# A change to a kernel

A Trainium2 kernel in Tile for eight cores. Each change is traced through the code before it is run; then its result is given, and at the end why.

## The inputs

The reference program's inputs, by name, type and shape, before any split over the cores:

~~~text
L0_attn_hidden_states: bfloat16 [4, 1024, 256]
L0_attn_queries: bfloat16 [4, 64, 256]
L0_attn_combiners: bfloat16 [4, 256, 64]
L0_ffn_W1: bfloat16 [8, 256, 1024]
L0_ffn_b1: bfloat16 [8, 1024]
L0_ffn_W2: bfloat16 [8, 1024, 256]
L0_ffn_b2: bfloat16 [8, 256]
L0_ffn_Wr: bfloat16 [256, 8]
L0_ffn_br: bfloat16 [8]
L0_c: bfloat16 [4, 256]
L0_wmod: bfloat16 [256, 1536]
L1_attn_w0: bfloat16 [256, 1024]
L1_attn_w1: bfloat16 [1024, 256]
L1_attn_w2: bfloat16 [256, 1024]
L1_ffn_router_w: bfloat16 [8, 256]
L1_ffn_expert_weights: bfloat16 [8, 256, 256]
L1_c: bfloat16 [4, 256]
L1_wmod: bfloat16 [256, 1536]
~~~

## The kernel

This version passes the check below. Parts that the changes do not touch are left out, as marked.

~~~python
import concourse.bass as bass
from concourse import mybir
from concourse.libnrt import get_dma_mask_from_physical, logical_to_physical_core_id
BF = mybir.dt.bfloat16
F32 = mybir.dt.float32
ALU = mybir.AluOpType
ACT = mybir.ActivationFunctionType
AX = mybir.AxisListType
GROUPS = [list(range(8))]
CAP = 56
def input_shard_spec():
    b = ("core_a", "core_b")
    return {
        "L0_attn_hidden_states": (b, None, None),
        "L0_c": (b, None),
        "L1_c": (b, None),
    }
def kernel(tc, ins, outs):
    nc = tc.nc
    with tc.sbuf_pool(name="flag", bufs=1) as fp:
        ok = fp.tile([128, 1], mybir.dt.int32, name="ok")
        with tc.sbuf_pool(name="cst", bufs=1) as cp, tc.sbuf_pool(name="wk", bufs=2) as wk, tc.psum_pool(
# ... lines 23 to 32 left out
def _emit(tc, nc, ins, outs, cp, wk, pp, ok):
    V, S, T, P, SY = nc.vector, nc.scalar, nc.tensor, nc.gpsimd, nc.sync
    def ct(shape, dt, name, tag=None):
        return cp.tile(shape, dt, name=name, tag=tag or name)
    def wt(shape, dt, name, bufs=2):
        return wk.tile(shape, dt, name=name, bufs=bufs)
    PS = {"w": 3, "y": 1, "acc": 2, "sm": 2}
    def ps(tag, shape, dt=F32):
        return pp.tile(shape, dt, name=f"ps_{tag}", tag=tag, bufs=PS[tag])
    def bc(ap, dims, shape):
        for d in dims:
            ap = ap.unsqueeze(d)
        return ap.to_broadcast(shape)
    x_in = ins["L0_attn_hidden_states"]
    pid = SY.partition_id()
    own = (pid % 2) * 512
    x_all = ct([128, 8, 256], BF, "x_all")
    SY.dma_start(x_all[:, 0:4, :], x_in[0, bass.ds(own, 512), :].rearrange("(n p) f -> p n f", p=128))
    SY.dma_start(x_all[:, 4:8, :], x_in[0, bass.ds(512 - own, 512), :].rearrange("(n p) f -> p n f", p=128))
    c_row = ct([4, 128], BF, "c_row")
    S.dma_start(c_row[0:2, :], ins["L0_c"][:, :].rearrange("o (k p) -> (o k) p", p=128))
# ... lines 54 to 62 left out
    SY.dma_start(wmod[0][:, :, 768:1536], wm0[:, :, 768:1536])
    wr0 = ct([128, 2, 8], BF, "wr0")
    SY.dma_start(wr0[:], ins["L0_ffn_Wr"][:, :].rearrange("(k p) e -> p k e", p=128))
    br0 = ct([1, 8], BF, "br0")
    SY.dma_start(br0[:], ins["L0_ffn_br"][:].rearrange("(o e) -> o e", o=1))
    b1r = ct([64, 128], BF, "b1r")
    SY.dma_start(b1r[:], ins["L0_ffn_b1"][:, :].rearrange("e (f p) -> (e f) p", p=128))
    b2 = ct([8, 256], BF, "b2")
    SY.dma_start(b2[:], ins["L0_ffn_b2"][:, :])
    rw1 = ct([8, 256], BF, "rw1")
    SY.dma_start(rw1[:], ins["L1_ffn_router_w"][:, :])
# ... lines 74 to 89 left out
    EW = ct([128, 2, 8, 256], BF, "EW")
    for k in range(2):
        SY.dma_start(EW[:, k], ins["L1_ffn_expert_weights"][:, k * 128 : (k + 1) * 128, :].rearrange("e p d -> p e d"))
    ones = ct([128, 128], BF, "ones")
    V.memset(ones[:], 1.0)
    scr = ct([128, 2], F32, "scr")
    S.activation(scr[:, 0:1], ones[:, 0:1], ACT.Silu)
    onesf = ct([128, 128], F32, "onesf")
    V.memset(onesf[:], 1.0)
    ident = ct([128, 128], BF, "ident")
    P.affine_select(out=ident[:], in_=ones[:], compare_op=ALU.is_equal, fill=0.0, base=0, pattern=[[-1, 128]], channel_multiplier=1)
    mhalf = ct([128, 4], F32, "mhalf")
    P.memset(mhalf[:], -0.5)
# ... lines 103 to 110 left out
    def late_consts():
        P.iota(iota_i[:], pattern=[[1, 64]], base=0, channel_multiplier=0)
        P.tensor_copy(iota8[:], iota_i[:, 0:8])
        P.tensor_scalar(iotas[:], iota_i[:], 1.0, None, op0=ALU.add)
        P.memset(iotas[:, CAP:64], -1.0)
        P.affine_select(out=triu[:], in_=ones[:], compare_op=ALU.is_ge, fill=0.0, base=0, pattern=[[1, 128]], channel_multiplier=-1)
    def later_consts():
        P.tensor_scalar(nident[:], ident[:], -1.0, None, op0=ALU.mult)
        P.memset(PT[:], 1.0)
        P.memset(sel[:], 1.0)
        P.affine_select(out=sel[:], in_=sel[:], compare_op=ALU.is_equal, fill=0.0, base=0, pattern=[[-1, 8], [0, 128]], channel_multiplier=1)
# ... lines 122 to 127 left out
    PT = ct([128, 8], F32, "PT")
# ... lines 129 to 136 left out
    cs = ct([128, 4], BF, "cs")
    col = [ct([128, 6, 2], F32, f"col{L}") for L in range(2)]
    gbc = [ct([128, 2, 256], F32, f"gbc{L}") for L in range(2)]
    QT = ct([128, 2, 256], BF, "QT")
    QD = ct([128, 2, 256], BF, "QD")
# ... lines 142 to 157 left out
    def mods_mm(L, v0, tag):
        pc = ps(tag, [128, 3, 2])
        for v_ in range(3):
            for ch in range(2):
                o = (v0 + v_) * 256 + ch * 128
                for k in range(2):
                    T.matmul(pc[:, v_, ch : ch + 1], wmod[L][:, k, o : o + 128], cs[:, 2 * L + k : 2 * L + k + 1], start=k == 0, stop=k == 1)
        return pc
    def mods_col(L, v0, pc):
        c = col[L]
        V.tensor_copy(c[:, v0 : v0 + 3, :], pc[:])
        V.tensor_scalar(c[:, v0 + 1, :], c[:, v0 + 1, :], 1.0, None, op0=ALU.add)
        g = c[:, v0 + 2, :]
        sg = wt([128, 2], F32, "sg")
        ab = wt([128, 2], F32, "ab")
        V.tensor_scalar(sg[:], g, 0.0, 2.0, op0=ALU.is_ge, op1=ALU.mult)
        V.scalar_tensor_tensor(ab[:], g, -1.0, g, op0=ALU.mult, op1=ALU.max)
        V.tensor_scalar(ab[:], ab[:], 0.25, None, op0=ALU.max)
        V.scalar_tensor_tensor(g, sg[:], -1.0, ab[:], op0=ALU.add, op1=ALU.mult)
    def gate_diag(L, v0):
        dg = wt([128, 2, 128], F32, "dg")
        for ch in range(2):
            P.tensor_scalar(dg[:, ch, :], ident[:], col[L][:, v0 + 2, ch : ch + 1], None, op0=ALU.mult)
        return dg
    def gate_bc(dg, lhs, dst, tag):
        pg = ps(tag, [128, 256])
        T.matmul(pg[:], lhs[:], dg[:].rearrange("p a b -> p (a b)"), start=True, stop=True)
        S.copy(dst, pg[:])
    def stats(i, src):
        V.bn_stats(st[:, i, :], src)
    def lnorm1(i, eng):
        dst, src = xn[:, i, :, 0:128], x_all[:, i, :].rearrange("p (c f) -> p c f", c=2)
        if eng == "s":
            S.activation(dst, src, ACT.Identity, bias=nma[:, i : i + 1], scale=ra[:, i : i + 1])
        else:
            V.tensor_scalar(dst, src, ra[:, i : i + 1], nma[:, i : i + 1], op0=ALU.mult, op1=ALU.add)
    pst = ps("sm", [128, 4], BF)
    T.transpose(pst[:], c_row[:], ident[0:4, 0:4])
    S.activation(cs[:], pst[:], ACT.Silu)
    for g in range(2):
        gs = slice(4 * g, 4 * g + 4)
        for i in range(4 * g, 4 * g + 4):
            V.bn_stats(st[:, i, :], x_all[:, i, :])
        for i in range(4 * g, 4 * g + 4):
            V.bn_aggr(mv[:, i, :], st[:, i, :])
        V.tensor_scalar(ve[:, gs], mv[:, gs, 1], 1e-5, None, op0=ALU.add)
        P.tensor_tensor(ra[:, gs], ve[:, gs], mhalf[:], op=ALU.pow)
    pc = mods_mm(0, 0, "y")
    pq = []
    for kc in range(2):
        p_ = ps("w", [128, 2, 128], BF)
        for ac in range(2):
            T.transpose(p_[:, ac, :], q_sb[:, ac, kc * 128 : (kc + 1) * 128], ident[:])
        S.copy(QT[:, kc, :], p_[:].rearrange("p a b -> p (a b)"))
    V.scalar_tensor_tensor(nma[:, 0:4], mv[:, 0:4, 0], -1.0, ra[:, 0:4], op0=ALU.mult, op1=ALU.mult)
    lnorm1(0, "v")
    lnorm1(1, "s")
    lnorm1(2, "v")
    mods_col(0, 0, pc)
    sa0, D0 = col[0][:, 0, :], col[0][:, 1, :]
    for kc in range(2):
        P.tensor_scalar(sab[:, kc, :], bdm[:], sa0[:, kc : kc + 1], None, op0=ALU.mult)
    for kc in range(2):
        P.tensor_scalar(Qs[:, kc, :], QT[:, kc, :], sa0[:, kc : kc + 1], None, op0=ALU.mult)
    late_consts()
    lnorm1(3, "s")
    V.scalar_tensor_tensor(nma[:, 4:8], mv[:, 4:8, 0], -1.0, ra[:, 4:8], op0=ALU.mult, op1=ALU.mult)
    lnorm1(4, "v")
    lnorm1(5, "v")
    lnorm1(6, "s")
    lnorm1(7, "v")
    for kc in range(2):
        V.tensor_scalar(cmD[:, kc, :], cmb[:, kc].rearrange("p a h -> p (a h)"), D0[:, kc : kc + 1], None, op0=ALU.mult)
    for ch in range(2):
        V.tensor_scalar(QD[:, ch, :], QT[:, ch, :], D0[:, ch : ch + 1], None, op0=ALU.mult)
    V.tensor_scalar(Ssa[:], sa0, 1024.0, None, op0=ALU.mult)
    gs = [ps("w", [128, 129]) for _ in range(2)]
    pts = [ps("acc", [128, 512], BF) for _ in range(2)]
    for i in (0, 2, 1, 3, 4, 5, 7, 6):
        for ch in range(2):
            T.matmul(gs[ch][:], xn[:, i, ch, 0:128], xn[:, i, ch, 0:129], start=i == 0, stop=i == 6)
            if i < 4:
                T.transpose(pts[ch][:, i * 128 : (i + 1) * 128], xn[:, i, ch, 0:128], ident[:])
    S.activation(hT[:, 1, :], pts[1][:], ACT.Identity, bias=sa0[:, 1:2], scale=D0[:, 1:2])
    for ch in range(2):
        S.copy(scol[:, ch : ch + 1], gs[ch][:, 128:129])
        V.tensor_tensor(Gb[:, ch, :], gs[ch][:, 0:128], bdm[:], op=ALU.mult)
        S.activation(sbd[:, ch, :], bdm[:], ACT.Copy, scale=scol[:, ch : ch + 1])
    for ch in range(2):
        V.scalar_tensor_tensor(v[:, ch : ch + 1], scol[:, ch : ch + 1], D0[:, ch : ch + 1], Ssa[:, ch : ch + 1], op0=ALU.mult, op1=ALU.add)
    pP1 = ps("w", [128, 2, 256])
    pP2 = ps("y", [128, 2, 256])
    pr1 = ps("sm", [128, 2, 256])
    for ch in range(2):
        T.matmul(pr1[:, ch, :], sab[:, ch, :], cmb[:, ch].rearrange("p a h -> p (a h)"), start=True, stop=True)
    for ch in range(2):
        T.matmul(pP1[:, ch, :], Gb[:, ch, :], cmD[:, ch, :], start=True, stop=True)
    for ch in range(2):
        T.matmul(pP2[:, ch, :], sbd[:, ch, :], cmD[:, ch, :], start=True, stop=True)
    pc = mods_mm(0, 3, "sm")
    S.copy(r1[:], pr1[:])
    dg = wt([128, 2, 128], F32, "dg")
    for ch in range(2):
        S.activation(dg[:, ch, :], ident[:], ACT.Copy, scale=col[0][:, 2, ch : ch + 1])
    V.tensor_copy(P1[:], pP1[:])
    for ch in range(2):
        V.tensor_scalar(Qv[:, ch, :], QT[:, ch, :], v[:, ch : ch + 1], None, op0=ALU.mult)
    gate_bc(dg, bdf, gm[:], "w")
    V.tensor_copy(P2[:], pP2[:])
    V.tensor_scalar(hT[:, 0, :], pts[0][:], D0[:, 0:1], sa0[:, 0:1], op0=ALU.mult, op1=ALU.add)
    sb0, Db0 = col[0][:, 3, :], col[0][:, 4, :]
    Wrm = ct([128, 2, 8], BF, "Wrm")
    sbb = ct([128, 2, 128], BF, "sbb")
    mods_col(0, 3, pc)
    dgb = gate_diag(0, 3)
    pas = [ps("acc", [128, 512]) for _ in range(2)]
    for h in range(2):
        T.matmul(pas[h][:], ident[:], x_all[:, 2 * h : 2 * h + 2, :].rearrange("p n f -> p (n f)"), start=True, stop=False, skip_group_check=True)
    pms = []
    for pr_ in range(2):
        pm = ps("w", [128, 128])
        pms.append(pm)
        sl = slice(pr_ * 128, (pr_ + 1) * 128)
        n = 0
        for l_, r_ in ((QD, P1), (Qs, P2), (Qv, r1)):
            for ch in range(2):
                T.matmul(pm[:], l_[:, ch, sl], r_[:, ch, sl], start=n == 0, stop=n == 5)
                n += 1
        V.tensor_tensor(Mb[:, pr_, :], pm[:], gm[:, sl], op=ALU.mult)
    for i in range(4):
        dst = pas[i // 2][:, (i % 2) * 256 : (i % 2) * 256 + 256]
        for ch in range(2):
            T.matmul(dst[:, ch * 128 : (ch + 1) * 128], hT[:, ch, i * 128 : (i + 1) * 128], Mb[:, ch, :], start=False, stop=True, skip_group_check=True)
    for k in range(2):
        V.tensor_scalar(sbb[:, k, :], ones[:], sb0[:, k : k + 1], None, op0=ALU.mult)
        V.tensor_scalar(Wrm[:, k, :], wr0[:, k, :], Db0[:, k : k + 1], None, op0=ALU.mult)
    def warm(n, tag):
        pd = ps(tag, [128, 512])
        for _ in range(n):
            T.matmul(pd[:], ident[:], x_warm, start=True, stop=True)
    x_warm = x_all[:, 0:2, :].rearrange("p n f -> p (n f)")
    def ln_stats(srcs, key):
        st_ = wt([128, 2, 6], F32, "st" + key)
        mv_ = wt([128, 2, 2], F32, "mv" + key)
        return st_, mv_
    def ln_rs(mv_, key):
        ve_ = wt([128, 2], F32, "ve" + key)
        V.tensor_scalar(ve_[:], mv_[:, :, 1], 1e-5, None, op0=ALU.add)
        r_ = wt([128, 2], F32, "r" + key)
        P.tensor_tensor(r_[:], ve_[:], mhalf[:, 0:2], op=ALU.pow)
        return r_
    def ln_apply(srcs, mv_, r_, xdst, key):
        nm = wt([128, 2], F32, "nm" + key)
        V.scalar_tensor_tensor(nm[:], mv_[:, :, 0], -1.0, r_[:], op0=ALU.mult, op1=ALU.mult)
        V.tensor_scalar(xdst[:, 0, :], srcs[0], r_[:, 0:1], nm[:, 0:1], op0=ALU.mult, op1=ALU.add)
        S.activation(xdst[:, 1, :], srcs[1], ACT.Identity, bias=nm[:, 1:2], scale=r_[:, 1:2])
    def ln_pre(srcs, key):
        st_, mv_ = ln_stats(srcs, key)
        for i in range(2):
            V.bn_stats(st_[:, i, :], srcs[i])
        for i in range(2):
            V.bn_aggr(mv_[:, i, :], st_[:, i, :])
        return mv_, ln_rs(mv_, key)
    def tr_half(xsrc):
        pts_ = []
        for ch in range(2):
            pt = ps("sm", [128, 256], BF)
            for t in range(2):
                T.transpose(pt[:, t * 128 : (t + 1) * 128], xsrc[:, t, ch * 128 : (ch + 1) * 128], ident[:])
            pts_.append(pt)
        return pts_
    def mod_half(pt, hT_, D, s):
        V.tensor_scalar(hT_[:, 0, :], pt[0][:], D[:, 0:1], s[:, 0:1], op0=ALU.mult, op1=ALU.add)
        S.activation(hT_[:, 1, :], pt[1][:], ACT.Identity, bias=s[:, 1:2], scale=D[:, 1:2])
    def top2(lg, name):
        mx = wt([128, 2, 8], F32, "mx" + name)
        ix = wt([128, 2, 8], mybir.dt.uint32, "ix" + name)
        for i in range(2):
            V.max(mx[:, i, :], lg[:, i, :])
        for i in range(2):
            V.max_index(ix[:, i, :], mx[:, i, :], lg[:, i, :])
        oh = wt([128, 2, 2, 8], F32, "oh" + name)
        V.tensor_tensor(oh[:], bc(iota8[:], [1, 1], [128, 2, 2, 8]), bc(ix[:, :, 0:2], [3], [128, 2, 2, 8]), op=ALU.is_equal)
        return mx, [oh[:, :, 0, :], oh[:, :, 1, :]]
    gb0 = gbc[0][:, 1, :]
    brb = ct([128, 8], F32, "brb")
    b1T = ct([128, 64], F32, "b1T")
    b2g = ct([8, 256], BF, "b2g")
    hidb = [ct([128, 8, 2, 64], BF, f"hid{i}") for i in range(3)]
    mxc = ct([128, 2], F32, "mxc")
    xh1 = [ct([128, 2, 256], BF, f"xn1_{h}") for h in range(2)]
    pass_src = [[pas[h][:, t * 256 : t * 256 + 256] for t in range(2)] for h in range(2)]
    moe_in = [None, None]
    pbr = ps("sm", [128, 8])
    for k in range(2):
        T.matmul(pbr[:], sbb[:, k, :], wr0[:, k, :], start=k == 0, stop=False)
    T.matmul(pbr[:], ones[0:1, :], br0[:], start=False, stop=True)
    pb1 = ps("sm", [128, 64], BF)
    T.transpose(pb1[:], b1r[:], ident[0:64, 0:64])
    pgb = ps("y", [128, 256])
    T.matmul(pgb[:], onesf[:], dgb[:].rearrange("p a b -> p (a b)"), start=True, stop=True)
    warm(6, "w")
    lna = [ln_pre(pass_src[0], "b"), None]
    S.copy(x1[:, 0:2, :].rearrange("p n f -> p (n f)"), pas[0][:])
    lna[1] = ln_pre(pass_src[1], "b")
    ln_apply([x1[:, 0, :], x1[:, 1, :]], *lna[0], xh1[0], "b")
    V.tensor_copy(brb[:], pbr[:])
    S.copy(gb0, pgb[:])
    for hb in hidb:
        P.memset(hb[:, :, :, CAP:64], 0.0)
    P.tensor_tensor(b2g[:], b2[:], gb0[0:8, :], op=ALU.mult)
    def prep0(h):
        xh = xh1[h]
        wtag = "sm" if h else "w"
        pt = tr_half(xh)
        xT = wt([128, 2, 256], BF, "xT", bufs=1)
        V.tensor_copy(xT[:, 0, :], pt[0][:])
        S.copy(xT[:, 1, :], pt[1][:])
        yield
        pl = ps("sm", [128, 2, 8])
        for t in range(2):
            for k in range(2):
                T.matmul(pl[:, t, :], xT[:, k, t * 128 : (t + 1) * 128], Wrm[:, k, :], start=k == 0, stop=k == 1)
        yield
        lg = wt([128, 2, 8], F32, "lg")
        V.tensor_tensor(lg[:], pl[:], bc(brb[:], [1], [128, 2, 8]), op=ALU.add)
        mx, oh = top2(lg, "0")
        mask = wt([128, 2, 8], BF, "mask")
        V.tensor_tensor(mask[:], oh[0], oh[1], op=ALU.add)
        if h:
            yield
        pcu = ps("sm", [128, 2, 8])
        T.matmul(pcu[:], triu[:], mask[:], start=True, stop=True)
        d = wt([128, 2], F32, "d")
        V.tensor_tensor(d[:], mx[:, :, 1], mx[:, :, 0], op=ALU.subtract)
        S.activation(d[:], d[:], ACT.Tanh, scale=0.5)
        yield
        cm = ct([128, 2, 8], F32, f"cm{h}")
        V.tensor_tensor(cm[:], pcu[:], mask[:], op=ALU.mult)
        Sm = ct([128, 8, 2, 64], BF, f"Sm{h}")
        for t in range(2):
            V.tensor_tensor(Sm[:, :, t, :], bc(iotas[:], [1], [128, 8, 64]), bc(cm[:, t, :], [2], [128, 8, 64]), op=ALU.is_equal)
            if h:
                yield
        xs = ct([128, 2, 8, 2, CAP], BF, f"xs{h}")
        for t in range(2):
            for ch in range(2):
                px = ps("y" if h == 0 and t == 1 and ch == 1 else wtag, [128, 8, CAP])
                T.matmul(px[:], xh[:, t, ch * 128 : (ch + 1) * 128], Sm[:, :, t, 0:CAP], start=True, stop=True)
                if ch == 0:
                    V.tensor_scalar(xs[:, ch, :, t, :], px[:], Db0[:, ch : ch + 1], sb0[:, ch : ch + 1], op0=ALU.mult, op1=ALU.add)
                else:
                    S.activation(xs[:, ch, :, t, :], px[:], ACT.Identity, bias=sb0[:, ch : ch + 1], scale=Db0[:, ch : ch + 1])
                if h:
                    yield
        moe_in[h] = [xs, None, None]
        if h == 0:
            yield
        w = wt([128, 2, 2], F32, "w12")
        V.tensor_scalar(w[:, :, 0], d[:], -0.5, 0.5, op0=ALU.mult, op1=ALU.add)
        V.tensor_scalar(w[:, :, 1], d[:], 0.5, 0.5, op0=ALU.mult, op1=ALU.add)
        ws = wt([128, 2, 8], F32, "ws")
        wst = wt([128, 2, 8], F32, "wst")
        V.tensor_tensor(ws[:], oh[0], w[:, :, 0:1].to_broadcast([128, 2, 8]), op=ALU.mult)
        V.tensor_tensor(wst[:], oh[1], w[:, :, 1:2].to_broadcast([128, 2, 8]), op=ALU.mult)
        wb = wt([128, 2, 8], BF, "wb")
        V.tensor_tensor(wb[:], ws[:], wst[:], op=ALU.add)
        yield
        Sw = wt([128, 8, 2, 64], BF, "Sw", bufs=1)
        for t in range(2):
            P.tensor_tensor(Sw[:, :, t, :], Sm[:, :, t, :], bc(wb[:, t, :], [2], [128, 8, 64]), op=ALU.mult)
        V.tensor_reduce(mxc[:, h : h + 1], cm[:], op=ALU.max, axis=AX.XY)
        yield
        pw = ps("sm", [8, 256], BF)
        for t in range(2):
            T.transpose(pw[:, t * 128 : (t + 1) * 128], wb[:, t, :], ident[:])
        wT = ct([8, 256], BF, f"wT{h}")
        V.tensor_copy(wT[:], pw[:])
        yield
        if h:
            yield
        pC = ps("sm", [128, 8, 128], BF)
        C = ct([128, 8, 128], BF, f"C{h}")
        for e in range(8):
            T.transpose(pC[:, e, :], Sw[:, e].rearrange("p t s -> p (t s)"), ident[:])
        S.copy(C[:], pC[:])
        moe_in[h] = [xs, C, wT]
    x2 = ct([128, 4, 256], F32, "x2")
    cnt = [0]
    def up(h, e):
# ... lines 448 to 450 left out
        for fg in range(2):
# ... lines 452 to 456 left out
            for f4 in range(4):
# ... lines 458 to 461 left out
                else:
                    V.tensor_scalar(hid[:, f, :, 0:CAP], pw[:, f4], bias, 0.0, op0=ALU.add, op1=ALU.max)
        return hid
    def down(h, e, hid):
        py = ps("y", [128, 256])
        for f in range(8):
            T.matmul(py[:], hid[:, f].rearrange("p t s -> p (t s)"), W2[e][:, f, :], start=f == 0, stop=f == 7)
        yb = wt([128, 256], BF, "yb", bufs=6)
        V.tensor_tensor(yb[:], py[:], gb0, op=ALU.mult)
        return yb
    accs = {}
    def comb(h, e, yb):
        xs, C, wT = moe_in[h]
        if e == 0:
            accs[h] = [ps("acc", [128, 256]) for _ in range(2)]
            for t in range(2):
                T.matmul(accs[h][t][:], wT[:, t * 128 : (t + 1) * 128], b2g[:], start=True, stop=False, skip_group_check=True)
        for t in range(2):
            sl = slice(t * 64, t * 64 + 64)
            T.matmul(accs[h][t][:], C[sl, e, :], yb[sl, :], start=False, stop=e == 7, skip_group_check=True)
        if e == 7:
            for t in range(2):
                V.tensor_tensor(x2[:, 2 * h + t, :], accs[h][t][:], x1[:, 2 * h + t, :], op=ALU.add)
    sa1, D1, sb1, Db1 = (col[1][:, q, :] for q in (0, 1, 3, 4))
    ga1, gb1 = gbc[1][:, 0, :], gbc[1][:, 1, :]
    aw1g = ct([128, 8, 256], BF, "aw1g", tag="x_all")
    rwT = ct([128, 2, 8], BF, "rwT")
    def setup1():
        pa_ = mods_mm(1, 0, "sm")
        pb_ = mods_mm(1, 3, "sm")
        yield
        mods_col(1, 0, pa_)
        mods_col(1, 3, pb_)
        d0 = gate_diag(1, 0)
        d1 = gate_diag(1, 3)
        yield
        yield
        yield
        gate_bc(d0, onesf, ga1, "sm")
        yield
        gate_bc(d1, onesf, gb1, "sm")
        yield
        prw = ps("sm", [128, 2, 8], BF)
        for k in range(2):
            T.transpose(prw[:, k, :], rw1[:, k * 128 : (k + 1) * 128], ident[0:8, 0:8])
        V.tensor_copy(rwT[:], prw[:])
    def pool_fold():
        for f in range(8):
            P.tensor_tensor(aw1g[:, f], aw1[:, f], ga1, op=ALU.mult)
            if f % 2:
                yield
        for e in range(8):
            for k in range(2):
                P.tensor_tensor(EW[:, k, e], EW[:, k, e], gb1, op=ALU.mult)
            yield
    h3T = [ct([128, 2, 256], BF, f"h3T{h}") for h in range(2)]
    xn2 = [ct([128, 2, 256], BF, f"xn2_{h}") for h in range(2)]
    def prep1(h):
        src = [x2[:, 2 * h, :], x2[:, 2 * h + 1, :]]
        l = ln_pre(src, "c")
        yield
        ln_apply(src, *l, xn2[h], "c")
        yield
        if h == 0:
            yield
        mod_half(tr_half(xn2[h]), h3T[h], D1, sa1)
    z0, z2 = [None, None], [None, None]
    la = ct([128, 4], F32, "la")
    def zphase(h):
        z0[h] = ct([128, 8, 256], BF, f"z0_{h}", tag=f"W2_{3 * h}")
        z2[h] = ct([128, 8, 256], BF, f"z2_{h}", tag=f"W2_{3 * h + 1}")
        hd = ct([128, 8, 256], BF, f"hd_{h}", tag=f"W2_{3 * h + 2}")
        for fg in range(4):
            p0, p2 = ps("w", [128, 2, 256]), ps("w" if fg % 2 else "y", [128, 2, 256])
            for pz_, w in ((p0, aw0), (p2, aw2)):
                for q in range(2):
                    f = 2 * fg + q
                    for k in range(2):
                        T.matmul(pz_[:, q, :], w[:, k, f * 128 : (f + 1) * 128], h3T[h][:, k, :], start=k == 0, stop=k == 1)
            fs = slice(2 * fg, 2 * fg + 2)
            s = wt([128, 2, 256], BF, "s", bufs=2)
            S.activation(s[:], p0[:], ACT.Silu)
            V.tensor_copy(z2[h][:, fs, :], p2[:])
            V.tensor_tensor(hd[:, fs, :], s[:], z2[h][:, fs, :], op=ALU.mult)
            S.copy(z0[h][:, fs, :], p0[:])
            yield
        po = ps("acc", [128, 2, 256])
        for ch in range(2):
            T.matmul(po[:, ch, :], nident[:], h3T[h][:, ch, :], start=True, stop=False, skip_group_check=True)
            for f in range(8):
                T.matmul(po[:, ch, :], aw1[:, f, ch * 128 : (ch + 1) * 128], hd[:, f, :], start=False, stop=f == 7, skip_group_check=True)
        for t in range(2):
            sq = wt([128, 2, 128], BF, "sq")
            S.activation(sq[:], po[:, :, t * 128 : (t + 1) * 128], ACT.Square, accum_out=la[:, 2 * h + t : 2 * h + t + 1])
    def run(g):
        for _ in g:
            pass
    g0 = prep0(0)
    next(g0)
    V.tensor_copy(b1T[:], pb1[:])
    S.copy(x1[:, 2:4, :].rearrange("p n f -> p (n f)"), pas[1][:])
    warm(1, "w")
    next(g0)
    warm(3, "w")
    next(g0)
    warm(2, "w")
    next(g0)
    ln_apply([x1[:, 2, :], x1[:, 3, :]], *lna[1], xh1[1], "b")
    warm(2, "w")
    later_consts()
    g1 = prep0(1)
    bg = [g0, g1, setup1()]
    def bgstep():
        while bg:
            try:
                next(bg[0])
                return
            except StopIteration:
                bg.pop(0)
    items = [(h, e) for h in range(2) for e in range(8)]
    hid = up(*items[0])
    next(g1)
    bgstep()
    pend = []
    def flush(keep):
        while len(pend) > keep:
            comb(*pend.pop(0))
    zg = [None, None]
    for n, (h, e) in enumerate(items):
        if n + 1 < 16:
            nxt = up(*items[n + 1])
        else:
            zg[0] = zphase(0)
            next(zg[0])
            nxt = None
        bgstep()
        yb = down(h, e, hid)
        bgstep()
        if e in (0, 4):
            flush(0)
            if e == 0 and h == 1:
                bg.append(prep1(0))
                bg.append(pool_fold())
        hid = nxt
        pend.append((h, e, yb))
    flush(0)
    while bg:
        bgstep()
    bg.append(prep1(1))
    bgstep()
    ev = ct([128, 8, 4], F32, "ev")
    rcv = [ct([128, 8, 256], BF, f"rcv{t}", tag=f"W1_{t}") for t in range(4)]
    with tc.collective(replica_groups=GROUPS, shared_outs=[ev[:]], sems=1) as cc:
        for _ in range(3):
# ... lines 616 to 620 left out
        for t in range(4):
            for q in range(2):
                P.memset(rcv[t][:, 4 * q : 4 * q + 4], 0.0)
        P.tensor_scalar(lossw[:], onesf[:], -0.001 / 131072.0, None, op0=ALU.mult)
        run(zphase(1))
        x_warm = aw1[:, 0:2, :].rearrange("p n f -> p (n f)")
        warm(6, "w")
        inc = cc.remote_dma_broadcast_einops(ev[:], la[:], remote_sem=cc.sems[0], repeat="R p f -> S p R f")
        cc.wait_inc(cc.sems[0], inc, acquire=[ev[:]])
    pl = ps("sm", [128, 32])
    T.matmul(pl[:], lossw[:], ev[:].rearrange("p r n -> p (r n)"), start=True, stop=True)
    warm(9, "w")
    ls = ct([128, 8], F32, "ls")
    V.tensor_reduce(ls[:], pl[:].rearrange("p (b c) -> p c b", b=4), op=ALU.add, axis=AX.X)
    dec = ct([128, 8], F32, "dec")
    V.tensor_scalar(dec[:], ls[:], 1.0, None, op0=ALU.add)
    V.tensor_tensor_scan(PT[:, 1:8], dec[:, 0:7], onesf[:, 0:7], 1.0, op0=ALU.mult, op1=ALU.mult)
    Po = ct([128, 4], F32, "Po")
    Po2 = ct([128, 4], F32, "Po2")
    x3 = ct([128, 4, 256], F32, "x3", tag="xn")
    h2s = {}
    def sweep_act(i):
        h, sl = i // 2, slice((i % 2) * 128, (i % 2) * 128 + 128)
        sh = ct([128, 2, 8, 128], BF, f"sh{i}", tag=f"W2_{(6, 7, 2, 5)[i]}")
        for q in range(2):
            fs = slice(4 * q, 4 * q + 4)
            S.activation(sh[:, 0, fs], z0[h][:, fs, sl], ACT.Silu, scale=PT[:, bass.ds(joff + i, 1)])
            V.tensor_tensor(sh[:, 1, fs], sh[:, 0, fs], z2[h][:, fs, sl], op=ALU.mult)
        h2s[i] = sh
    def sweep_mm(i):
        po = ps("w", [128, 256])
        for f in range(8):
            T.matmul(po[:], h2s[i][:, 1, f, :], aw1g[:, f, :], start=f == 0, stop=f == 7)
        V.scalar_tensor_tensor(x3[:, i, :], po[:], Po2[:, i : i + 1], x2[:, i, :], op0=ALU.mult, op1=ALU.add)
    ffn_in = [None, None]
    def prep2(h, mv_, r_):
# ... lines 657 to 662 left out
        yield
        pl = ps("w", [128, 2, 8])
        for t in range(2):
            for k in range(2):
                T.matmul(pl[:, t, :], h4T[:, k, t * 128 : (t + 1) * 128], rwT[:, k, :], start=k == 0, stop=k == 1)
        yield
        mx = wt([128, 2, 8], F32, "mx1")
        ix = wt([128, 2, 8], mybir.dt.uint32, "ix1")
        for i in range(2):
            V.max(mx[:, i, :], pl[:, i, :])
        el = wt([128, 2, 8], F32, "el")
        V.tensor_tensor(el[:], pl[:], mx[:, :, 0:1].to_broadcast([128, 2, 8]), op=ALU.subtract)
        S.activation(el[:], el[:], ACT.Exp)
        for i in range(2):
            V.max_index(ix[:, i, :], mx[:, i, :], pl[:, i, :])
        oh = wt([128, 2, 2, 8], F32, "oh1")
        V.tensor_tensor(oh[:], bc(iota8[:], [1, 1], [128, 2, 2, 8]), bc(ix[:, :, 0:2], [3], [128, 2, 2, 8]), op=ALU.is_equal)
        mask = wt([128, 2, 8], F32, "mask1")
        V.tensor_tensor(mask[:], oh[:, :, 0, :], oh[:, :, 1, :], op=ALU.add)
        yield
        es = wt([128, 2, 2], F32, "es")
# ... lines 684 to 697 left out
        wb = wt([128, 2, 8], BF, "wb1")
        V.tensor_tensor(wb[:], em[:], bc(dn[:], [2], [128, 2, 8]), op=ALU.mult)
        V.tensor_tensor(bt[:], bt[:], dn[:], op=ALU.mult)
        xb = wt([128, 2, 256], F32, "xb")
# ... lines 702 to 704 left out
        yield
        pw = ps("sm", [8, 256], BF)
        for t in range(2):
            T.transpose(pw[:, t * 128 : (t + 1) * 128], wb[:, t, :], ident[:])
        wT = wt([8, 256], BF, "wT1")
        V.tensor_copy(wT[:], pw[:])
# ... lines 711 to 713 left out
    def ffn_w(i):
# ... lines 715 to 718 left out
        for q in range(2):
            pb = ps("w", [128, 4, 128])
            for e4 in range(4):
                T.matmul(pb[:, e4, :], sel[:, q * 4 + e4, :], wT[:, ts], start=True, stop=True)
            S.copy(wbc[:, q * 4 : q * 4 + 4], pb[:])
        yield
        for q in range(2):
            es = slice(q * 4, q * 4 + 4)
            for k in range(2):
                V.tensor_tensor(xw[:, es, k, :], bc(h4T[:, k, ts], [1], [128, 4, 128]), wbc[:, es], op=ALU.mult)
        xws[i] = xw
        yield
    pfs = {}
    def ffn_mm(i):
        pf = ps("acc", [128, 256])
        for e in range(8):
            for k in range(2):
                T.matmul(pf[:], xws[i][:, e, k, :], EW[:, k, e, :], start=e == 0 and k == 0, stop=e == 7 and k == 1)
        pfs[i] = pf
    def ffn_o(i):
        ob = wt([128, 256], BF, "ob")
        V.tensor_tensor(ob[:], pfs[i][:], ffn_in[i // 2][2][:, i % 2, :], op=ALU.add)
        return ob
# ... lines 742 to 765 left out
    def check_prep():
        V.reciprocal(eps[:], Po2[:])
        V.tensor_scalar(eps[:], eps[:], -1.0, None, op0=ALU.add)
        for i in range(4):
            P.tensor_scalar(nidE[:, i, :], nident[:], eps[:, i : i + 1], None, op0=ALU.mult)
        V.tensor_scalar(ovf[:], mxc[:], CAP + 0.5, 1e9, op0=ALU.is_gt, op1=ALU.mult)
    chk = {}
    def check(i, ch):
        sl = slice((i % 2) * 128, (i % 2) * 128 + 128)
        if ch == 0:
            chk[i] = ps("acc" if i == 3 else "y", [128, 2, 128])
        po = chk[i]
        T.matmul(po[:, ch, :], nident[:], h3T[i // 2][:, ch, sl], start=True, stop=False, skip_group_check=True)
        T.matmul(po[:, ch, :], nidE[:, i, :], h3T[i // 2][:, ch, sl], start=False, stop=False, skip_group_check=True)
        for f in range(8):
            T.matmul(po[:, ch, :], aw1[:, f, ch * 128 : (ch + 1) * 128], h2s[i][:, 1, f, :], start=False, stop=f == 7, skip_group_check=True)
    def check_sq(i):
        sq = wt([128, 2, 128], BF, "sq")
        S.activation(sq[:], chk[i][:], ACT.Square, scale=Po2[:, i : i + 1], accum_out=la2[:, i : i + 1])
    def flag_send(cc):
        dl = ct([128, 6], F32, "dl")
        V.tensor_tensor(dl[:, 0:4], la2[:], la[:], op=ALU.subtract)
        V.scalar_tensor_tensor(dl[:, 0:4], dl[:, 0:4], -1.0, dl[:, 0:4], op0=ALU.mult, op1=ALU.max)
        V.tensor_copy(dl[:, 4:6], ovf[:])
        V.tensor_reduce(fs_[:], dl[:], op=ALU.add, axis=AX.X)
        cc.remote_dma_broadcast_einops(fev[:].unsqueeze(2), fs_[:], remote_sem=cc.sems[4], repeat="R p f -> S p R f")
    def flag_recv(cc):
        cc.wait_inc(cc.sems[4], 16, acquire=[fev[:]])
        pk = ps("sm", [128, 8])
        T.matmul(pk[:], onesf[:], fev[:], start=True, stop=True)
        tot = ct([128, 1], F32, "tot")
        V.tensor_reduce(tot[:], pk[:], op=ALU.add, axis=AX.X)
        V.tensor_scalar(ok[:], tot[:], 2000.0, None, op0=ALU.is_le)
    with tc.collective(replica_groups=GROUPS, shared_outs=[r_[:] for r_ in rcv] + [fev[:]], sems=5) as cc:
# ... lines 800 to 837 left out
        next(w[1])
        warm(3, "acc")
        next(w[0])
        next(g1)
# ... lines 842 to 863 left out
def _emit_general(tc, nc, ins, outs, cp, wk, pp):
    V, S, T, P, SY = nc.vector, nc.scalar, nc.tensor, nc.gpsimd, nc.sync
    def ct(shape, dt, name):
        return cp.tile(shape, dt, name=name)
    def psbig(name):
        return pp.tile([128, 512], F32, name=name, tag="big", bufs=4)
    def pssm(shape, dt, name):
        return pp.tile(shape, dt, name=name, tag="sm", bufs=2)
    def psacc(name):
        return pp.tile([128, 512], F32, name=name, tag="acc", bufs=2)
    x_in = ins["L0_attn_hidden_states"]
    pid = SY.partition_id()
    own = (pid % 2) * 512
    x_all = ct([128, 8, 256], BF, "x_all")
    SY.dma_start(x_all[:, 0:4, :], x_in[0, bass.ds(own, 512), :].rearrange("(n p) f -> p n f", p=128))
    SY.dma_start(x_all[:, 4:8, :], x_in[0, bass.ds(512 - own, 512), :].rearrange("(n p) f -> p n f", p=128))
    c_row = ct([4, 128], BF, "c_row")
    S.dma_start(c_row[0:2, :], ins["L0_c"][:, :].rearrange("o (k p) -> (o k) p", p=128))
# ... lines 882 to 890 left out
    P.dma_start(cmb[:, 1], ins["L0_attn_combiners"][:, 128:256, :].rearrange("a p h -> p a h"))
    wr0 = ct([128, 2, 8], BF, "wr0")
    P.dma_start(wr0[:], ins["L0_ffn_Wr"][:, :].rearrange("(k p) e -> p k e", p=128))
    br0 = ct([1, 8], BF, "br0")
    P.dma_start(br0[:], ins["L0_ffn_br"][:].rearrange("(o e) -> o e", o=1))
    b1r = ct([64, 128], BF, "b1r")
    P.dma_start(b1r[:], ins["L0_ffn_b1"][:, :].rearrange("e (f p) -> (e f) p", p=128))
    b2 = ct([8, 256], BF, "b2")
    P.dma_start(b2[:], ins["L0_ffn_b2"][:, :])
    rw1 = ct([8, 256], BF, "rw1")
    P.dma_start(rw1[:], ins["L1_ffn_router_w"][:, :])
    W1, W2 = [], []
    for e in range(8):
        w = wk.tile([128, 2, 1024], BF, name="W1", bufs=3)
        SY.dma_start(w[:], ins["L0_ffn_W1"][e, :, :].rearrange("(k p) h -> p k h", p=128))
        W1.append(w)
        w = wk.tile([128, 8, 256], BF, name="W2", bufs=3)
# ... lines 908 to 916 left out
    EW = ct([128, 2, 8, 256], BF, "EW")
    for k in range(2):
        SY.dma_start(EW[:, k], ins["L1_ffn_expert_weights"][:, k * 128 : (k + 1) * 128, :].rearrange("e p d -> p e d"))
    ones = ct([128, 128], BF, "ones")
    P.memset(ones[:], 1.0)
    ident = ct([128, 128], BF, "ident")
    P.affine_select(out=ident[:], in_=ones[:], compare_op=ALU.is_equal, fill=0.0, base=0, pattern=[[-1, 128]], channel_multiplier=1)
    bdm = ct([128, 128], BF, "bdm")
    P.memset(bdm[:], 0.0)
    P.memset(bdm[0:64, 0:64], 1.0)
    P.memset(bdm[64:128, 64:128], 1.0)
    onesf = ct([128, 128], F32, "onesf")
    P.memset(onesf[:], 1.0)
    iota_i = ct([128, 8], mybir.dt.int32, "iota_i")
    P.iota(iota_i[:], pattern=[[1, 8]], base=0, channel_multiplier=0)
# ... lines 932 to 935 left out
    ps = pssm([128, 4], BF, "cT")
    T.transpose(ps[:], c_row[:], ident[0:4, 0:4])
    cs = ct([128, 4], BF, "cs")
    S.activation(cs[:], ps[:], ACT.Silu)
    csb = ct([128, 4, 128], BF, "csb")
    for i in range(4):
        V.tensor_scalar(csb[:, i, :], ones[:], cs[:, i : i + 1], None, op0=ALU.mult)
    colv, gbc = [None, None], [None, None]
    def mods(L):
        pc = pssm([128, 4, 2], F32, f"pc{L}")
        for vi, v in enumerate((0, 1, 3, 4)):
            for ch in range(2):
                o = v * 256 + ch * 128
                for k in range(2):
                    T.matmul(pc[:, vi, ch : ch + 1], wmod[L][:, k, o : o + 128], cs[:, 2 * L + k : 2 * L + k + 1], start=k == 0, stop=k == 1)
        col = ct([128, 4, 2], F32, f"col{L}")
        V.tensor_copy(col[:], pc[:])
        for vi in (1, 3):
            V.tensor_scalar(col[:, vi, :], pc[:, vi, :], 1.0, None, op0=ALU.add)
        colv[L] = col
        pg = psbig(f"pg{L}")
        for gi, v in enumerate((2, 5)):
            for k in range(2):
                T.matmul(pg[:, gi * 256 : gi * 256 + 256], csb[:, 2 * L + k, :], wmod[L][:, k, v * 256 : v * 256 + 256], start=k == 0, stop=k == 1)
        sg = wk.tile([128, 512], F32, name="sg", bufs=1)
        ab = wk.tile([128, 512], F32, name="ab", bufs=1)
        g = ct([128, 2, 256], F32, f"gbc{L}")
        V.tensor_scalar(sg[:], pg[:], 0.0, 2.0, op0=ALU.is_ge, op1=ALU.mult)
        V.tensor_scalar(ab[:], pg[:], -1.0, None, op0=ALU.mult)
        V.tensor_tensor(ab[:], ab[:], pg[:], op=ALU.max)
        V.tensor_scalar(ab[:], ab[:], 0.25, None, op0=ALU.max)
        V.scalar_tensor_tensor(g[:].rearrange("p a f -> p (a f)"), sg[:], -1.0, ab[:], op0=ALU.add, op1=ALU.mult)
        gbc[L] = g
    mods(0)
    sa0, D0 = colv[0][:, 0, :], colv[0][:, 1, :]
    QT = ct([128, 2, 256], BF, "QT")
    for kc in range(2):
        pq = pssm([128, 2, 128], BF, "pq")
        for ac in range(2):
            T.transpose(pq[:, ac, :], q_sb[:, ac, kc * 128 : (kc + 1) * 128], ident[:])
        V.tensor_copy(QT[:, kc, :], pq[:].rearrange("p a b -> p (a b)"))
    pb1 = pssm([128, 64], BF, "pb1")
# ... lines 978 to 985 left out
    QD = ct([128, 2, 256], BF, "QD")
# ... lines 987 to 1002 left out
    def ln_stats(srcs, n, name):
        st = wk.tile([128, n, 6], F32, name=f"st{name}", bufs=1)
        mv = wk.tile([128, n, 2], F32, name=f"mv{name}", bufs=1)
        for i in range(n):
            V.bn_stats(st[:, i, :], srcs(i))
            V.bn_aggr(mv[:, i, :], st[:, i, :])
        r = wk.tile([128, n], F32, name=f"r{name}", bufs=1)
        S.activation(r[:], mv[:, :, 1], ACT.Sqrt, bias=epst[:])
        V.reciprocal(r[:], r[:])
        nm = wk.tile([128, n], F32, name=f"nm{name}", bufs=1)
        V.scalar_tensor_tensor(nm[:], mv[:, :, 0], -1.0, r[:], op0=ALU.mult, op1=ALU.mult)
        return r, nm
    def normalize(dst, src, r, nm, i, eng):
        if eng == "v":
            V.tensor_scalar(dst, src, r[:, i : i + 1], nm[:, i : i + 1], op0=ALU.mult, op1=ALU.add)
        else:
            S.activation(dst, src, ACT.Identity, bias=nm[:, i : i + 1], scale=r[:, i : i + 1])
    def transpose_mod(xn, hT, scol, bcol):
        for ch in range(2):
            pt = pp.tile([128, 512], BF, name="pt", tag="sm", bufs=2)
            for i in range(4):
                T.transpose(pt[:, i * 128 : (i + 1) * 128], xn[:, i, ch * 128 : (ch + 1) * 128], ident[:])
            if ch == 0:
                V.tensor_scalar(hT[:, ch, :], pt[:], scol[:, ch : ch + 1], bcol[:, ch : ch + 1], op0=ALU.mult, op1=ALU.add)
            else:
                S.activation(hT[:, ch, :], pt[:], ACT.Identity, bias=bcol[:, ch : ch + 1], scale=scol[:, ch : ch + 1])
# ... lines 1029 to 1079 left out
    sb0, Db0 = colv[0][:, 2, :], colv[0][:, 3, :]
# ... lines 1081 to 1086 left out
    def top2(hT_, wr_, brow, name):
        pl = pssm([128, 4, 8], F32, f"pl{name}")
        for i in range(4):
            for k in range(2):
                T.matmul(pl[:, i, :], hT_[:, k, i * 128 : (i + 1) * 128], wr_[:, k, :], start=k == 0, stop=k == 1 and brow is None)
            if brow is not None:
                T.matmul(pl[:, i, :], ones[0:1, :], brow[:], start=False, stop=True)
        lg = wk.tile([128, 4, 8], F32, name=f"lg{name}", bufs=1)
        V.tensor_copy(lg[:], pl[:])
        mx = wk.tile([128, 4, 8], F32, name=f"mx{name}", bufs=1)
        ix = wk.tile([128, 4, 8], mybir.dt.uint32, name=f"ix{name}", bufs=1)
        for i in range(4):
            V.max(mx[:, i, :], lg[:, i, :])
            V.max_index(ix[:, i, :], mx[:, i, :], lg[:, i, :])
        ixf = wk.tile([128, 4, 2], F32, name=f"ixf{name}", bufs=1)
        V.tensor_copy(ixf[:], ix[:, :, 0:2])
        oh = []
        for k in range(2):
            o = wk.tile([128, 4, 8], F32, name=f"oh{name}{k}", bufs=1)
            V.tensor_tensor(o[:], iota8[:].unsqueeze(1).to_broadcast([128, 4, 8]), ixf[:, :, k : k + 1].to_broadcast([128, 4, 8]), op=ALU.is_equal)
            oh.append(o)
        return lg, mx, oh
    lg, mx, oh = top2(h1T, wr0, br0, "r0")
    d = wk.tile([128, 4], F32, name="d0", bufs=1)
    V.tensor_tensor(d[:], mx[:, :, 1], mx[:, :, 0], op=ALU.subtract)
    th = wk.tile([128, 4], F32, name="th", bufs=1)
    S.activation(th[:], d[:], ACT.Tanh, scale=0.5)
    w12 = wk.tile([128, 2, 4], F32, name="w12", bufs=1)
# ... lines 1115 to 1117 left out
    wt = wk.tile([128, 4, 8], F32, name="wt", bufs=1)
# ... lines 1119 to 1133 left out
    for e in range(8):
        hid = wk.tile([128, 8, 512], BF, name="hid", bufs=2)
# ... lines 1136 to 1171 left out
    PT = ct([128, 8], F32, "PT")
# ... lines 1173 to 1179 left out
    def hidden():
        for i in range(4):
            sl = slice(i * 128, (i + 1) * 128)
            s2 = wk.tile([128, 8, 128], BF, name="s2", bufs=2)
            S.activation(s2[:], z0[:, :, sl], ACT.Silu, scale=Po[:, i : i + 1])
            V.tensor_tensor(hd[:, :, sl], s2[:], z2[:, :, sl], op=ALU.mult)
# ... lines 1186 to 1188 left out
    with tc.collective(replica_groups=GROUPS, shared_outs=[e_[:] for e_ in ev], sems=7) as cc:
        for n in range(7):
            hidden()
            for ch in range(2):
# ... lines 1193 to 1195 left out
                for i in range(4):
                    sl = slice(i * 128, (i + 1) * 128)
                    df = wk.tile([128, 128], F32, name="df")
                    V.scalar_tensor_tensor(df[:], po[:, sl], Po2[:, i : i + 1], h3T[:, ch, sl], op0=ALU.mult, op1=ALU.subtract)
                    sq = wk.tile([128, 128], F32, name="sq")
# ... lines 1201 to 1206 left out
            ls = wk.tile([128, 8], F32, name="ls", bufs=1)
            V.tensor_reduce(ls[:], pl[:].rearrange("p (b c) -> p c b", b=4), op=ALU.add, axis=AX.X)
            dec = wk.tile([128, 8], F32, name="dec", bufs=1)
# ... lines 1210 to 1215 left out
    for i in range(4):
# ... lines 1217 to 1220 left out
        t = wk.tile([128, 256], F32, name="t3")
# ... lines 1222 to 1229 left out
    lg, mx, oh = top2(h4T, rwT, None, "r1")
    el = wk.tile([128, 4, 8], F32, name="el", bufs=1)
    V.tensor_tensor(el[:], mx[:], mx[:, :, 0:1].to_broadcast([128, 4, 8]), op=ALU.subtract)
    S.activation(el[:], el[:], ACT.Exp)
    es = wk.tile([128, 4], F32, name="es", bufs=1)
    V.tensor_reduce(es[:], el[:], op=ALU.add, axis=AX.X)
    V.reciprocal(es[:], es[:])
    pk = wk.tile([128, 4, 2], F32, name="pk", bufs=1)
    V.tensor_tensor(pk[:], el[:, :, 0:2], es[:].unsqueeze(2).to_broadcast([128, 4, 2]), op=ALU.mult)
    dn = wk.tile([128, 4], F32, name="dn", bufs=1)
    V.scalar_tensor_tensor(dn[:], pk[:, :, 0], 1e-6, pk[:, :, 1], op0=ALU.add, op1=ALU.add)
    V.reciprocal(dn[:], dn[:])
    wk2 = wk.tile([128, 4, 2], F32, name="wk2", bufs=1)
    V.tensor_tensor(wk2[:], pk[:], dn[:].unsqueeze(2).to_broadcast([128, 4, 2]), op=ALU.mult)
    pw_ = wk.tile([128, 4, 2], F32, name="pw_", bufs=1)
    V.tensor_tensor(pw_[:], pk[:], wk2[:], op=ALU.mult)
    bt = wk.tile([128, 4], F32, name="bt", bufs=1)
    V.tensor_tensor(bt[:], pw_[:, :, 0], pw_[:, :, 1], op=ALU.add)
    ws1 = ct([128, 4, 8], F32, "ws1")
    wt = wk.tile([128, 4, 8], F32, name="wtb", bufs=1)
# ... lines 1250 to 1255 left out
    for i in range(4):
        acc = wk.tile([128, 256], F32, name="acc")
# ... lines 1258 to 1289 left out
~~~

## The check

Each version is built for the chip and then run in the instruction-level simulator with its race detector on. The run must end, and the outputs must be finite and agree with the reference within bounds. A version can fail by a data race, a semaphore race, a deadlock, NaN or inf, wrong values, a read of memory that it has not written, or a refusal by the build. The simulator fills memory that was never written with NaN and refuses most reads of bytes that still belong to an earlier tile. Tile gives a tile its slot at its first write; tiles of one tag take their slots in the order in which the code first writes them, while other ready work may be reordered; a deadlock over slots is found when the kernel is built.

## Change 1, to the kernel above

~~~diff
--- before.py
+++ after.py
@@ -262,17 +262,26 @@
     V.tensor_copy(P1[:], pP1[:])
     for ch in range(2):
         V.tensor_scalar(Qv[:, ch, :], QT[:, ch, :], v[:, ch : ch + 1], None, op0=ALU.mult)
+    S.copy(col[0][:, 3:6, :], pc[:])
     gate_bc(dg, bdf, gm[:], "w")
     V.tensor_copy(P2[:], pP2[:])
     V.tensor_scalar(hT[:, 0, :], pts[0][:], D0[:, 0:1], sa0[:, 0:1], op0=ALU.mult, op1=ALU.add)
     sb0, Db0 = col[0][:, 3, :], col[0][:, 4, :]
     Wrm = ct([128, 2, 8], BF, "Wrm")
-    sbb = ct([128, 2, 128], BF, "sbb")
-    mods_col(0, 3, pc)
+    sbT = ct([128, 2], BF, "sbT")
+    c0 = col[0]
+    ga_, gl, gh = (wt([128, 2], F32, f"gate{i}") for i in range(3))
+    P.tensor_scalar(gh[:], c0[:, 5, :], 0.25, None, op0=ALU.max)
+    P.tensor_scalar(gl[:], c0[:, 5, :], -0.25, None, op0=ALU.min)
+    P.tensor_scalar(ga_[:], c0[:, 5, :], 0.0, None, op0=ALU.is_ge)
+    P.tensor_tensor(gh[:], gh[:], gl[:], op=ALU.subtract)
+    P.tensor_tensor(gh[:], gh[:], ga_[:], op=ALU.mult)
+    P.tensor_tensor(c0[:, 5, :], gh[:], gl[:], op=ALU.add)
     dgb = gate_diag(0, 3)
-    pas = [ps("acc", [128, 512]) for _ in range(2)]
-    for h in range(2):
-        T.matmul(pas[h][:], ident[:], x_all[:, 2 * h : 2 * h + 2, :].rearrange("p n f -> p (n f)"), start=True, stop=False, skip_group_check=True)
+    P.tensor_scalar(c0[:, 4, :], c0[:, 4, :], 1.0, None, op0=ALU.add)
+    P.tensor_copy(sbT[:], sb0)
+    for k in range(2):
+        P.tensor_scalar(Wrm[:, k, :], wr0[:, k, :], Db0[:, k : k + 1], None, op0=ALU.mult)
     pms = []
     for pr_ in range(2):
         pm = ps("w", [128, 128])
@@ -284,13 +293,13 @@
                 T.matmul(pm[:], l_[:, ch, sl], r_[:, ch, sl], start=n == 0, stop=n == 5)
                 n += 1
         V.tensor_tensor(Mb[:, pr_, :], pm[:], gm[:, sl], op=ALU.mult)
+    pas = [ps("acc", [128, 512]) for _ in range(2)]
+    for h in range(2):
+        T.matmul(pas[h][:], ident[:], x_all[:, 2 * h : 2 * h + 2, :].rearrange("p n f -> p (n f)"), start=True, stop=False, skip_group_check=True)
     for i in range(4):
         dst = pas[i // 2][:, (i % 2) * 256 : (i % 2) * 256 + 256]
         for ch in range(2):
             T.matmul(dst[:, ch * 128 : (ch + 1) * 128], hT[:, ch, i * 128 : (i + 1) * 128], Mb[:, ch, :], start=False, stop=True, skip_group_check=True)
-    for k in range(2):
-        V.tensor_scalar(sbb[:, k, :], ones[:], sb0[:, k : k + 1], None, op0=ALU.mult)
-        V.tensor_scalar(Wrm[:, k, :], wr0[:, k, :], Db0[:, k : k + 1], None, op0=ALU.mult)
     def warm(n, tag):
         pd = ps(tag, [128, 512])
         for _ in range(n):
@@ -340,7 +349,7 @@
         V.tensor_tensor(oh[:], bc(iota8[:], [1, 1], [128, 2, 2, 8]), bc(ix[:, :, 0:2], [3], [128, 2, 2, 8]), op=ALU.is_equal)
         return mx, [oh[:, :, 0, :], oh[:, :, 1, :]]
     gb0 = gbc[0][:, 1, :]
-    brb = ct([128, 8], F32, "brb")
+    brb = ct([1, 8], F32, "brb")
     b1T = ct([128, 64], F32, "b1T")
     b2g = ct([8, 256], BF, "b2g")
     hidb = [ct([128, 8, 2, 64], BF, f"hid{i}") for i in range(3)]
@@ -348,11 +357,11 @@
     xh1 = [ct([128, 2, 256], BF, f"xn1_{h}") for h in range(2)]
     pass_src = [[pas[h][:, t * 256 : t * 256 + 256] for t in range(2)] for h in range(2)]
     moe_in = [None, None]
-    pbr = ps("sm", [128, 8])
+    pbr = ps("sm", [1, 8])
     for k in range(2):
-        T.matmul(pbr[:], sbb[:, k, :], wr0[:, k, :], start=k == 0, stop=False)
-    T.matmul(pbr[:], ones[0:1, :], br0[:], start=False, stop=True)
-    pb1 = ps("sm", [128, 64], BF)
+        T.matmul(pbr[:], sbT[:, k : k + 1], wr0[:, k, :], start=k == 0, stop=False)
+    T.matmul(pbr[:], ones[0:1, 0:1], br0[:], start=False, stop=True)
+    pb1 = ps("w", [128, 64], BF)
     T.transpose(pb1[:], b1r[:], ident[0:64, 0:64])
     pgb = ps("y", [128, 256])
     T.matmul(pgb[:], onesf[:], dgb[:].rearrange("p a b -> p (a b)"), start=True, stop=True)
@@ -360,9 +369,8 @@
     lna = [ln_pre(pass_src[0], "b"), None]
     S.copy(x1[:, 0:2, :].rearrange("p n f -> p (n f)"), pas[0][:])
     lna[1] = ln_pre(pass_src[1], "b")
+    V.tensor_copy(brb[:], pbr[:])
     ln_apply([x1[:, 0, :], x1[:, 1, :]], *lna[0], xh1[0], "b")
-    V.tensor_copy(brb[:], pbr[:])
-    S.copy(gb0, pgb[:])
     for hb in hidb:
         P.memset(hb[:, :, :, CAP:64], 0.0)
     P.tensor_tensor(b2g[:], b2[:], gb0[0:8, :], op=ALU.mult)
@@ -376,12 +384,11 @@
         yield
         pl = ps("sm", [128, 2, 8])
         for t in range(2):
+            T.matmul(pl[:, t, :], onesf[0:1, :], brb[:], start=True, stop=False)
             for k in range(2):
-                T.matmul(pl[:, t, :], xT[:, k, t * 128 : (t + 1) * 128], Wrm[:, k, :], start=k == 0, stop=k == 1)
-        yield
-        lg = wt([128, 2, 8], F32, "lg")
-        V.tensor_tensor(lg[:], pl[:], bc(brb[:], [1], [128, 2, 8]), op=ALU.add)
-        mx, oh = top2(lg, "0")
+                T.matmul(pl[:, t, :], xT[:, k, t * 128 : (t + 1) * 128], Wrm[:, k, :], start=False, stop=k == 1)
+        yield
+        mx, oh = top2(pl, "0")
         mask = wt([128, 2, 8], BF, "mask")
         V.tensor_tensor(mask[:], oh[0], oh[1], op=ALU.add)
         if h:
@@ -559,15 +566,15 @@
     g0 = prep0(0)
     next(g0)
     V.tensor_copy(b1T[:], pb1[:])
+    S.copy(gb0, pgb[:])
     S.copy(x1[:, 2:4, :].rearrange("p n f -> p (n f)"), pas[1][:])
     warm(1, "w")
     next(g0)
-    warm(3, "w")
+    warm(4, "w")
     next(g0)
     warm(2, "w")
     next(g0)
     ln_apply([x1[:, 2, :], x1[:, 3, :]], *lna[1], xh1[1], "b")
-    warm(2, "w")
     later_consts()
     g1 = prep0(1)
     bg = [g0, g1, setup1()]
~~~

### Trace

1. The diff, hunk by hunk.
 - Hunk 1 adds `S.copy(col[0][:, 3:6, :], pc[:])`, replaces `mods_col(0, 3, pc)` by Pool arithmetic on `col[0]`, adds `sbT` [128, 2] and `gate0..2`, drops `sbb`, and moves `Wrm` to Pool. The two `pas` tiles (tag `acc`) leave their place before the `pms` loop.
 - Hunk 2 puts `pas` after that loop and removes the old `sbb`/`Wrm` writers.
 - Hunk 3 makes `brb` [1, 8].
 - Hunk 4 makes `pbr` [1, 8] from `sbT`, and moves `pb1` from tag `sm` to `w`.
 - Hunk 5 moves `brb`'s copy ahead of `ln_apply` and removes `S.copy(gb0, pgb[:])`.
 - Hunk 6 adds the bias to `pl` by matmul, and `top2` reads `pl` in PSUM.
 - Hunk 7 inserts `S.copy(gb0, pgb[:])` after `next(g0)` and changes the `warm` counts.

2. Does `col[0][:, 3:6, :]` have its writer before the Pool readers? `pc = mods_mm(0, 3, "sm")` fills [128, 3, 2], and `S.copy` moves all six columns to rows 3, 4 and 5 before any of the Pool lines. Shapes agree. ScalarE may read PSUM, and Pool then touches only SBUF. The `S.activation(dg...)` reading row 2 uses a different row. This place closes.

3. Is the gate value the same? The old value is (2·[g>=0] − 1)·max(|g|, 0.25). The new one is (gh − gl)·[g>=0] + gl, with gh = max(g, 0.25) and gl = min(g, −0.25).
 - g = 1: gh = 1, gl = −0.25, so 1.25·1 − 0.25 = 1.
 - g = −0.1: gl = −0.25, mask 0, so −0.25.
 - g = 0: 0.5 − 0.25 = 0.25, and the old form gives 0.25.
 The values agree. `gate_diag(0, 3)` reads row 5 after the final add.

4. Do `Wrm` and `sbT` see the right rows? `P.tensor_scalar(c0[:, 4, :], c0[:, 4, :], 1.0, ...)` precedes `Wrm`, so `Db0` is one plus the modulation, as `mods_col` made it. `P.tensor_copy(sbT[:], sb0)` rounds row 3 to bf16, as `sbb` did. Tile orders these accesses across engines. Both tiles have writers.

5. Does moving `pas` make a slot cycle in `acc`? The tag has two slots: `pts[0]` and `pts[1]` first, then `pas[0]` and `pas[1]`. The readers of `pts` are `S.activation(hT[:, 1, :], pts[1][:], ...)` and `V.tensor_scalar(hT[:, 0, :], pts[0][:], ...)`, both written earlier and neither needing `pas`. Each `pas` bank opens with one 512-column `start=True` matmul, and the later 128-column matmuls use `start=False`. No cycle, and no cleared partial sum.

6. Do `sm` and `w` still turn over?
 - `sm`, two slots: `pr1`, `pc`, `pbr`, then two `pt` of `tr_half`. `pr1` is read by `S.copy(r1[:], ...)`, `pc` by the new `S.copy`, `pbr` by the `brb` copy written before `prep0` starts.
 - `w`, three slots: `pm`, `pm`, `pb1`, warm(6), warm(1). `pb1` is held until `V.tensor_copy(b1T[:], pb1[:])`, which follows the first `next(g0)`. That stage takes only `sm`, so it does not need the held slot.
 - `y`: `pgb` is held until the moved `S.copy(gb0, ...)`. The next `y` tile in `prep0(0)` comes at a later `next(g0)`.
 Each tag advances.

7. Is the bias still right? `pbr` is `sbT[:, k]`.T @ `wr0[:, k]`, giving [1, 8], then `ones[0:1, 0:1]` (bf16) times `br0` [1, 8] adds the row. Then `onesf[0:1, :]` times `brb` (both F32, one partition) gives [128, 8] with `start=True`, and two matmuls follow with `start=False`. For t = 1, `start=True` clears bits over the bank, but the t = 0 group is finished. The Trainium skill's PSUM page says that such a clear touches the bits and not the data, so t = 0's eight columns survive.

8. May `top2` read `pl` from PSUM? `V.max` has one PSUM input, and `V.max_index` takes `mx` from SBUF and `pl` from PSUM. At most one tensor input is PSUM. `pl` stays live until `max_index`; `pcu` takes the other `sm` slot or waits for vector work that does not need `pcu`. This closes.

9. Hunk 5 and hunk 7 together: who writes `gb0` before its first read? `gb0 = gbc[0][:, 1, :]`. In program order the lines after the change run: `lna[1] = ln_pre(...)`, `V.tensor_copy(brb[:], pbr[:])`, `ln_apply(...)`, the `hidb` memsets, then `P.tensor_tensor(b2g[:], b2[:], gb0[0:8, :], op=ALU.mult)`. That last line is unchanged and stays at its place. The only printed write to `gb0`, `S.copy(gb0, pgb[:])`, now stands after `g0 = prep0(0)`, `next(g0)` and the `b1T` copy, all of which come later.

10. Could something else fill those bytes? `prep0` is only defined between, and its body runs at `next(g0)`. `gate_bc(dg, bdf, gm[:], "w")` writes `gm`, not `gbc[0]`. The other `gate_bc` calls target `ga1` and `gb1`, which are `gbc[1]`. `gbc[0]` has its own tag `gbc0`, with no alias printed. Lines 142 to 157 are left out, but the passing code's write at the old place is the one that supplied the value.

11. Could scheduling save it? Tile records dependencies from the order in which the code traces accesses. A read traced before the write yields a write-after-read edge: the later `S.copy` waits for the Pool read. So the order is fixed the wrong way, on every schedule. The Pool multiply reads 8 partitions of 256 F32 values (1 KiB each) that nothing has written; the tile's slot is given only at its first write, which has not been traced yet.

12. Consequence downstream: `b2g` would carry those bytes into `accs[h][t]` through `wT`, hence into `x2` and the output. The read itself comes before any such value appears, so the unwritten read is met first. A NaN is the next face of the same fault.

13. Weighing: hunks 1 to 4 and 6 close, and the tag order stays free of cycles. The one certain fault is `b2g`'s read of `gb0` ahead of its only printed writer, independent of timing. The forecast is a failure by a read of memory that was never written, with NaN as the less likely form.

Verdict before the run: it reads memory that it has not written, or goes out of bounds (chance of passing: 3 in 100).

### Result

The version read memory that it had not written, or went out of bounds.

~~~text
concourse.bass_interp.WorkerFailure: Worker process crashed during simulation: 1 (exit code 1), 2 (exit code 1), 3 (exit code 1), 4 (exit code 1), 5 (exit code 1), 6 (exit code 1), 7 (exit code 1), 8 (exit code 1)
Worker 1 raised RuntimeError: Attempt to read data for sbuf tensor gbc0_216 (id: 62) accessed memory that's uninitialized
(The other workers' errors are in this exception's `raised`, and on stderr.)
~~~

## Trying a fix

Steps 9 to 11 found it: the message's `gbc0_216` is `gbc[0]`, whose row 1 is `gb0`, read for `b2g` before its copy. The multiply must follow the copy; moving it, rather than the copy, keeps the change's later ScalarE placement. No other printed `gb0` reader precedes it.

~~~diff
--- before.py
+++ after.py
@@ -374,5 +374,4 @@
     for hb in hidb:
         P.memset(hb[:, :, :, CAP:64], 0.0)
-    P.tensor_tensor(b2g[:], b2[:], gb0[0:8, :], op=ALU.mult)
     def prep0(h):
         xh = xh1[h]
@@ -568,4 +567,5 @@
     V.tensor_copy(b1T[:], pb1[:])
     S.copy(gb0, pgb[:])
+    P.tensor_tensor(b2g[:], b2[:], gb0[0:8, :], op=ALU.mult)
     S.copy(x1[:, 2:4, :].rearrange("p n f -> p (n f)"), pas[1][:])
     warm(1, "w")
~~~

The multiply now records a dependency on the copy, and the first reader of `b2g`, in `comb` at `e == 0`, still comes later. `gb0`'s reader in `down` is later too. The patch adds no tile. The first stage of `prep0(0)` takes no `y` slot, so `pgb` can wait. The remaining risk is a second fault in the Pool gate arithmetic, the bias matmul or the changed tags, and the trace found none there. Chance of passing: 90 in 100.

The patched version passed the check.

The run confirms that the multiply placed behind the copy ends the unwritten read, and that the outputs agree with the reference; the patched version was not run on a chip. The patch cures the fault and adds only the order that the data needs. It gives up the multiply's early place in the code, and no part of the change. Moving the copy back above the multiply would mend it too, but would undo that part of the change.

## Why change 1 failed

The deciding rule comes from how Tile works: it derives dependencies from the order in which accesses are traced, so a write traced after a read can be made to wait for that read, and never the reverse. Before the change, `S.copy(gb0, pgb[:])` stood above the multiply, so the multiply waited for it.

A chip would be harmed too: it would multiply `b2` by whatever bytes lie there, and `b2g` enters `accs` through the `wT` matmul and then `x2`. That damage was not run.

The trace in hindsight. Steps 9 to 11 decided it, and they hold. The first result settles the doubt in step 10 about a writer in the left-out lines 142 to 157. Recounted and correct: gate values 1, −0.25 and 0.25 in step 3, and 256 F32 values as 1 KiB in step 11. The build finds slot deadlocks, and the failing version was built and reached the simulator, so the slot orders of steps 5 and 6 had already been accepted. Its run stopped at the unwritten read before its outputs could be compared, so it did not judge the values behind steps 3, 5, 7 and 8. The patched version keeps those edits and passed with its outputs within bounds, though no run tested any of them alone.

To carry over. When a change moves the write of a buffer later in a Tile kernel, find every reader of each alias of it (here `gb0`) that stays between the old place and the new one, since the traced order decides which waits for which.
